# A change to a kernel

A Trainium2 kernel in Tile for eight cores. Each change is traced through the code before it is run; then its result is given, and at the end why.

## The inputs

From the reference program:

~~~python
kernel_name = 'mk_macaron_d1_jaxref_r8_138754'
~~~

The reference program's inputs, by name, type and shape, before any split over the cores:

~~~text
L0_attn_x: bfloat16 [2, 1024, 128]
L0_attn_Wq: bfloat16 [128, 128]
L0_attn_bq: bfloat16 [128]
L0_attn_Wk: bfloat16 [128, 1024]
L0_attn_bk: bfloat16 [1024]
L0_attn_Wv: bfloat16 [128, 1024]
L0_attn_bv: bfloat16 [1024]
L0_attn_Wo: bfloat16 [1024, 128]
L0_attn_bo: bfloat16 [128]
L0_attn_Wc: bfloat16 [8, 64]
L0_ffn_group_centroids: bfloat16 [8, 128]
L0_ffn_expert_centroids: bfloat16 [32, 128]
L0_ffn_bias: bfloat16 [32]
L0_ffn_wg: bfloat16 [32, 128, 256]
L0_ffn_wu: bfloat16 [32, 128, 256]
L0_ffn_wd: bfloat16 [32, 256, 128]
L0_ffn_sg: bfloat16 [128, 256]
L0_ffn_su: bfloat16 [128, 256]
L0_ffn_sd: bfloat16 [256, 128]
~~~

## The kernel

This version passes the check below.

~~~python
import contextlib
import numpy as np
import concourse.bass as bass
from concourse import mybir
F32 = mybir.dt.float32
BF = mybir.dt.bfloat16
AF = mybir.ActivationFunctionType
OP = mybir.AluOpType
AX = mybir.AxisListType
R8 = ("core_a", "core_b", "hbm")
GROUPS = [list(range(8))]
E, G, H, D = 32, 8, 256, 128
CAP = 320
def input_shard_spec():
    return {
        "L0_attn_x": (None, R8, None),
        "L0_attn_Wq": (None, R8),
        "L0_attn_bq": (R8,),
        "L0_attn_Wk": (None, R8),
        "L0_attn_Wv": (None, R8),
    }
def kernel(tc, ins, outs):
    nc = tc.nc
    st = contextlib.ExitStack()
    with st:
        st.enter_context(tc.manual_schedule(engines={mybir.EngineType.PE, mybir.EngineType.DVE}))
        clock = [0.0]
        chains = []
        def spawn(gen, delay=0.0):
            chains.append([clock[0] + delay, gen])
        nested = [False]
        def tick(dt):
            clock[0] += dt
            if nested[0]:
                return
            nested[0] = True
            due = [c for c in chains if c[0] <= clock[0]]
            for c in due:
                with tc.high_priority():
                    lat = next(c[1], None)
                if lat is None:
                    chains.remove(c)
                else:
                    c[0] = clock[0] + lat
            nested[0] = False
        def drain(gen):
            if nested[0]:
                for _ in gen:
                    pass
                chains[:] = [c for c in chains if c[1] is not gen]
            while any(c[1] is gen for c in chains):
                tick(0.25)
        cst = st.enter_context(tc.sbuf_pool(name="cst", bufs=1))
        sb = st.enter_context(tc.sbuf_pool(name="sb", bufs=1))
        ps = st.enter_context(tc.psum_pool(name="ps", bufs=1))
        dram = st.enter_context(tc.tile_pool(name="dram", bufs=3, space=bass.MemoryType.DRAM))
        def psA(name, shape=(128, 512), dt=F32):
            return ps.tile(list(shape), dt, name=name, tag="A", bufs=6)
        def psX(name, shape, dt=F32):
            return ps.tile(list(shape), dt, name=name, tag="X", bufs=2)
        def after(dmas, mm):
            for d in dmas:
                tc.add_manual_dep(d.ins, mm.ins.name, mybir.DependencyInfo(
                    mybir.DependencyClass.Sync, mybir.DependencyReason.DATA), reason="pace the weight loads")
        x_bf = cst.tile([128, 2, D], BF, name="x_bf")
        cent_bf = cst.tile([G + E, D], BF, name="cent_bf")
        sgu = cst.tile([128, 2, H], BF, name="sgu")
        bias_bf = cst.tile([128, E], BF, name="bias_bf")
        nc.sync.dma_start(out=x_bf[:], in_=ins["L0_attn_x"].rearrange("b p d -> p b d"))
        nc.scalar.dma_start(out=cent_bf[0:G, :], in_=ins["L0_ffn_group_centroids"][:, :])
        nc.sync.dma_start(out=cent_bf[G:, :], in_=ins["L0_ffn_expert_centroids"][:, :])
        nc.scalar.dma_start(out=bias_bf[:], in_=ins["L0_ffn_bias"][:].unsqueeze(0).broadcast_to([128, E]))
        nc.sync.dma_start(out=sgu[:, 0, :], in_=ins["L0_ffn_sg"][:, :])
        nc.sync.dma_start(out=sgu[:, 1, :], in_=ins["L0_ffn_su"][:, :])
        wg = cst.tile([128, E, H], BF, name="wg")
        wu = cst.tile([128, E, H], BF, name="wu")
        wd = cst.tile([128, E, 2, D], BF, name="wd")
        sd = cst.tile([128, 2, D], BF, name="sd")
        warm = cst.tile([128, 512], BF, name="warm")
        nc.vector.memset(warm[:], 0.0)
        dum = cst.tile([128, 1], F32, name="dum")
        nc.vector.memset(dum[:], 0.0)
        nc.scalar.activation(out=dum[:], in_=dum[:], func=AF.Silu)
        pwm = psA("pwm")
        def warmup(n):
            for _ in range(n):
                nc.tensor.matmul(pwm[:], lhsT=warm[:, 0:128], rhs=warm[:], start=True, stop=True)
        def wload(c0, c1):
            a = nc.sync.dma_start(out=wg[:, c0:c1, :], in_=ins["L0_ffn_wg"][c0:c1].rearrange("e d h -> d e h"))
            b = nc.sync.dma_start(out=wu[:, c0:c1, :], in_=ins["L0_ffn_wu"][c0:c1].rearrange("e d h -> d e h"))
            return [a, b]
        def wdload(c0, c1):
            return [nc.sync.dma_start(
                out=wd[:, c0:c1, :, :], in_=ins["L0_ffn_wd"][c0:c1].rearrange("e (p j) d -> p e j d", j=2))]
        wload(0, 2)
        wload(2, 4)
        wload(4, 8)
        nc.sync.dma_start(out=sd[:], in_=ins["L0_ffn_sd"].rearrange("(p j) d -> p j d", j=2))
        wload(8, 12)
        wload(12, 16)
        wload(16, 20)
        tab = np.zeros((8, 8, 128), np.float32)
        for r in range(8):
            tab[r, :r, :] = 1.0
        tabd = nc.inline_tensor(tab)
        rmask = cst.tile([8, 128], F32, name="rmask")
        pid = nc.sync.partition_id()
        nc.sync.dma_start(out=rmask[:], in_=tabd[bass.ds(pid, 1), :, :].rearrange("o k m -> (o k) m"))
        idb = cst.tile([128, 128], BF, name="idb")
        idf = cst.tile([128, 128], F32, name="idf")
        for t in (idb, idf):
            nc.gpsimd.memset(t[:], 0.0)
            nc.gpsimd.affine_select(out=t[:], in_=t[:], compare_op=OP.not_equal, fill=1.0, base=0,
                                    pattern=[[-1, 128]], channel_multiplier=1)
        cpow = cst.tile([128, 2], F32, name="cpow")
        nc.vector.memset(cpow[:], -0.5)
        ones_bf = cst.tile([128, 128], BF, name="ones_bf")
        nc.vector.memset(ones_bf[:], 1.0)
        ones8 = cst.tile([8, 128], F32, name="ones8")
        nc.vector.memset(ones8[:], 1.0)
        tri = cst.tile([128, 128], BF, name="tri")
        x0 = sb.tile([128, 2, D], F32, name="x0")
        def ln_stats(xt, bs, nm):
            n = len(bs)
            s6 = sb.tile([128, n, 6], F32, name="s6" + nm)
            mv = sb.tile([128, n, 2], F32, name="mv" + nm)
            rstd = sb.tile([128, n], F32, name="rstd" + nm)
            ve = sb.tile([128, n], F32, name="ve" + nm)
            for k, b in enumerate(bs):
                nc.vector.bn_stats(out=s6[:, k, :], in_=xt[:, b, :])
            for k, b in enumerate(bs):
                nc.vector.bn_aggr(out=mv[:, k, :], in_=s6[:, k, :])
            nc.vector.tensor_scalar(out=ve[:], in0=mv[:, :, 1], scalar1=1e-5, scalar2=None, op0=OP.add)
            nc.gpsimd.tensor_tensor(out=rstd[:], in0=ve[:], in1=cpow[:, 0:n], op=OP.pow)
            return mv, rstd
        ch = cst.tile([128, G + E], BF, name="ch")
        cl = cst.tile([128, G + E], BF, name="cl")
        def centroids():
            n = G + E
            c6 = sb.tile([n, 6], F32, name="c6")
            cmv = sb.tile([n, 2], F32, name="cmv")
            cn = sb.tile([n, D], F32, name="cn")
            css = sb.tile([n, 1], F32, name="css")
            crn = sb.tile([n, 1], F32, name="crn")
            nc.vector.bn_stats(out=c6[:], in_=cent_bf[:])
            nc.vector.bn_aggr(out=cmv[:], in_=c6[:])
            nc.vector.scalar_tensor_tensor(out=css[:], in0=cmv[:, 0:1], scalar=cmv[:, 0:1], in1=cmv[:, 1:2], op0=OP.mult, op1=OP.add)
            nc.vector.tensor_scalar(out=css[:], in0=css[:], scalar1=float(D), scalar2=1e-24, op0=OP.mult, op1=OP.max)
            nc.gpsimd.tensor_tensor(out=crn[:], in0=css[:], in1=cpow[0:n, 0:1], op=OP.pow)
            yield
            nc.vector.tensor_scalar(out=cn[:], in0=cent_bf[:], scalar1=cmv[:, 0:1], scalar2=crn[:], op0=OP.subtract, op1=OP.mult)
            pc = psA("pc", [128, n])
            nc.tensor.transpose(pc[:], cn[:], idf[0:n, 0:n])
            nc.scalar.copy(out=ch[:], in_=pc[:])
            nc.vector.tensor_tensor(out=cl[:], in0=pc[:], in1=ch[:], op=OP.subtract)
        class Moe:
            def __init__(self, xt, bs, nm, n_early, n_pe, chunks, prior=None, src=None):
                self.n_pe, self.chunks = n_pe, chunks
                self.xt, self.bs, self.nm, self.n_early, self.prior = xt, bs, nm, n_early, prior
                self.src = xt if src is None else src
                self.n = len(bs)
                self.slow = 1.0
                self.ngated = 0
                self.W = 128 * self.n
                self.misc = psA
                self.acc = {}
                self.nacc = {b: 0 for b in bs}
            def stats(self):
                nm, n, W, xt = self.nm, self.n, self.W, self.src
                self.mv, self.rstd = ln_stats(xt, self.bs, nm)
                if xt is x_bf:
                    pr = psA("pr" + nm, [128, n, 128], BF)
                    for k, b in enumerate(self.bs):
                        nc.tensor.transpose(pr[:, k, :], xt[:, b, :], idb[:])
                    self.sT = [sb.tile([128, W], BF, name="xr" + nm)]
                    nc.scalar.copy(out=self.sT[0][:], in_=pr[:].rearrange("p k t -> p (k t)"))
            def normed(self):
                nm, n, W, xt, mv, rstd = self.nm, self.n, self.W, self.src, self.mv, self.rstd
                raw = xt is x_bf
                dt = BF if raw else F32
                xh = sb.tile([128, n, D], dt, name="xh" + nm)
                for k, b in enumerate(self.bs):
                    nc.vector.tensor_scalar(out=xh[:, k, :], in0=xt[:, b, :], scalar1=mv[:, k, 0:1],
                                            scalar2=rstd[:, k:k + 1], op0=OP.subtract, op1=OP.mult)
                self.xh = xh
            def turned(self):
                nm, n, W, xh = self.nm, self.n, self.W, self.xh
                raw = self.src is x_bf
                dt = BF if raw else F32
                ident = idb if raw else idf
                self.xT = sb.tile([128, W], BF, name="xT" + nm)
                pT = psA("pT" + nm, [128, n, 128], dt)
                for k in range(n):
                    nc.tensor.transpose(pT[:, k, :], xh[:, k, :], ident[:])
                pTf = pT[:].rearrange("p k t -> p (k t)")
                nc.scalar.copy(out=self.xT[:], in_=pTf)
                if not raw:
                    xTl = sb.tile([128, W], BF, name="xTl" + nm)
                    nc.vector.tensor_tensor(out=xTl[:], in0=pTf, in1=self.xT[:], op=OP.subtract)
                    self.sT = [self.xT, xTl]
            def inverse(self):
                nm, n, mv, rstd = self.nm, self.n, self.mv, self.rstd
                raw = self.src is x_bf
                n2 = sb.tile([128, n], F32, name="n2" + nm)
                self.inv = sb.tile([128, n], F32, name="inv" + nm)
                nc.vector.tensor_tensor(out=n2[:], in0=rstd[:], in1=rstd[:], op=OP.mult)
                nc.vector.scalar_tensor_tensor(out=n2[:], in0=n2[:], scalar=float(D), in1=mv[:, :, 1], op0=OP.mult, op1=OP.mult)
                nc.vector.tensor_scalar(out=n2[:], in0=n2[:], scalar1=1e-24, scalar2=None, op0=OP.max)
                nc.gpsimd.tensor_tensor(out=self.inv[:], in0=n2[:], in1=cpow[:, 0:n], op=OP.pow)
                if raw:
                    nc.gpsimd.tensor_tensor(out=self.inv[:], in0=self.inv[:], in1=rstd[:], op=OP.mult)
            def scores(self):
                nm, n = self.nm, self.n
                psc = self.misc("psc" + nm, [128, n, G + E])
                for k in range(n):
                    pairs = [(self.sT[0], ch), (self.sT[0], cl)] + [(t, ch) for t in self.sT[1:]]
                    for q, (t, c) in enumerate(pairs):
                        nc.tensor.matmul(psc[:, k, :], lhsT=t[:, k * 128:(k + 1) * 128], rhs=c[:],
                                         start=(q == 0), stop=(q == len(pairs) - 1))
                self.psc = psc
            def select(self):
                nm, n, sc = self.nm, self.n, self.psc
                t8 = sb.tile([128, n, 8], F32, name="t8" + nm)
                pen = sb.tile([128, n, G], F32, name="pen" + nm)
                bp = sb.tile([128, n, E], F32, name="bp" + nm)
                mk = sb.tile([128, n, E], F32, name="mk" + nm)
                e8 = sb.tile([128, n, 8], F32, name="e8" + nm)
                msk = sb.tile([128, n, E], BF, name="msk" + nm)
                self.msk = msk
                for k in range(n):
                    nc.vector.max(out=t8[:, k, :], in_=sc[:, k, 0:G])
                for k in range(n):
                    nc.vector.tensor_scalar(out=pen[:, k, :], in0=sc[:, k, 0:G], scalar1=t8[:, k, 3:4], scalar2=-1e9,
                                            op0=OP.is_lt, op1=OP.mult)
                for k in range(n):
                    nc.vector.tensor_tensor(
                        out=bp[:, k, :].rearrange("p (g q) -> p g q", q=4),
                        in0=bias_bf[:].rearrange("p (g q) -> p g q", q=4),
                        in1=pen[:, k, :].unsqueeze(2).broadcast_to([128, G, 4]), op=OP.add)
                for k in range(n):
                    nc.vector.scalar_tensor_tensor(out=mk[:, k, :], in0=sc[:, k, G:], scalar=self.inv[:, k:k + 1],
                                                   in1=bp[:, k, :], op0=OP.mult, op1=OP.add)
                for k in range(n):
                    nc.vector.max(out=e8[:, k, :], in_=mk[:, k, :])
                for k in range(n):
                    nc.vector.tensor_scalar(out=msk[:, k, :], in0=mk[:, k, :], scalar1=e8[:, k, 3:4], scalar2=None, op0=OP.is_ge)
                self.mk, self.e8 = mk, e8
            def count(self):
                nm, n, msk, mk, e8 = self.nm, self.n, self.msk, self.mk, self.e8
                pct = self.misc("pct" + nm, [1, n * E])
                mm = nc.tensor.matmul(pct[:], lhsT=ones_bf[:, 0:1], rhs=msk[:].rearrange("p k e -> p (k e)"), start=True, stop=True)
                if self is A:
                    after(wdload(12, 16) + wdload(0, 4), mm)
                cnt = sb.tile([1, n * E], F32, name="cnt" + nm)
                self.cnts = sb.tile([8, n * E], F32, name="cnts" + nm)
                nc.vector.tensor_copy(out=cnt[:], in_=pct[:])
                with tc.collective(replica_groups=GROUPS, shared_outs=[self.cnts[:]], sems=1) as cc:
                    (recv,) = cc.sems
                    inc = cc.remote_dma_broadcast_einops(self.cnts[:], cnt[:], remote_sem=recv, repeat="R p f -> S (R p) f")
                    cc.wait_inc(recv, inc, acquire=[self.cnts[:]])
                nb = sb.tile([128, n], F32, name="nb" + nm)
                nc.gpsimd.tensor_scalar(out=nb[:], in0=e8[:, :, 0], scalar1=-0.5, scalar2=None, op0=OP.mult)
                th = sb.tile([128, n, E], F32, name="th" + nm)
                for k in range(n):
                    nc.scalar.activation(out=th[:, k, :], in_=mk[:, k, :], func=AF.Tanh, scale=0.5, bias=nb[:, k:k + 1])
                om = sb.tile([128, n, E], F32, name="om" + nm)
                self.exs = sb.tile([128, n, E], F32, name="exs" + nm)
                nc.gpsimd.tensor_scalar(out=om[:], in0=th[:], scalar1=-1.0, scalar2=1.0, op0=OP.mult, op1=OP.add)
                nc.gpsimd.tensor_scalar(out=th[:], in0=th[:], scalar1=1.0, scalar2=None, op0=OP.add)
                yield 1.4
                nc.vector.reciprocal(out=om[:], in_=om[:])
                nc.gpsimd.tensor_tensor(out=th[:], in0=th[:], in1=om[:], op=OP.mult)
                nc.gpsimd.tensor_tensor(out=self.exs[:], in0=th[:], in1=msk[:], op=OP.mult)
                yield 1.0
                self.den = sb.tile([128, n], F32, name="den" + nm)
                nc.vector.tensor_reduce(out=self.den[:], in_=self.exs[:], axis=AX.X, op=OP.add)
                nc.vector.reciprocal(out=self.den[:], in_=self.den[:])
            def position(self):
                nm, n, W = self.nm, self.n, self.W
                pos = self.misc("pos" + nm, [128, n, E])
                for k, b in enumerate(self.bs):
                    mms = [(tri[:], self.msk[:, k, :]), (rmask[:], self.cnts[:, k * E:(k + 1) * E])]
                    if b == 1:
                        first = self.cnts[:, 0:E] if n == 2 else self.prior.cnts[:, 0:E]
                        mms.append((ones8[:], first))
                    for q, (l, r) in enumerate(mms):
                        self.pos_mm = nc.tensor.matmul(pos[:, k, :], lhsT=l, rhs=r, start=(q == 0), stop=(q == len(mms) - 1))
                self.pos = pos
                if self is A:
                    after(wdload(16, 20) + wdload(4, 8) + wdload(8, 12), self.pos_mm)
            def weigh(self):
                nm, n, pos = self.nm, self.n, self.pos
                fl = lambda t: t[:].rearrange("p k e -> p (k e)")
                den = self.den
                gk = sb.tile([128, n, E], F32, name="gk" + nm)
                gate = sb.tile([128, n, E], BF, name="gate" + nm)
                nc.vector.scalar_tensor_tensor(out=fl(gk), in0=fl(pos), scalar=float(CAP), in1=fl(self.exs), op0=OP.is_lt, op1=OP.mult)
                nc.vector.tensor_tensor(out=gate[:], in0=gk[:], in1=den[:].unsqueeze(2).broadcast_to([128, n, E]), op=OP.mult)
                self.gate = gate
            def gates(self):
                nm, n, W, gate = self.nm, self.n, self.W, self.gate
                e0, nk = self.n_early, self.n_pe
                self.gb = sb.tile([128, E, W], BF, name="gb" + nm, tag="gb%d" % n, bufs=3 - n)
                per = 512 // W
                for e in range(e0, e0 + nk, per):
                    pg = psA("pgb", [128, per, W])
                    for k in range(per):
                        for t in range(n):
                            nc.tensor.matmul(pg[:, k, t * 128:(t + 1) * 128],
                                             lhsT=gate[:, t, e + k:e + k + 1].broadcast_to([128, 128]), rhs=idb[:], start=True, stop=True)
                    nc.scalar.copy(out=self.gb[:, e:e + per, :], in_=pg[:])
                pgt = self.misc("pgt" + nm, [E, n, 128], BF)
                for k in range(n):
                    nc.tensor.transpose(pgt[:, k, :], gate[:, k, :], idb[:])
                gT = sb.tile([E, W], BF, name="gT" + nm)
                nc.vector.tensor_copy(out=gT[:], in_=pgt[:].rearrange("e k t -> e (k t)"))
                gd = dram.tile([E, W], BF, name="gd" + nm)
                nc.sync.dma_start(out=gd[:], in_=gT[:])
                reads = []
                for c, step in self.chunks:
                    reads.append(nc.sync.dma_start(out=self.gb[:, c:c + step, :],
                                      in_=gd[c:c + step, :].unsqueeze(0).broadcast_to([128, step, W])))
                if self is A:
                    after(wload(22, 24) + wdload(20, 24) + wload(24, 28) + wdload(24, 28)
                          + wload(28, 32) + wdload(28, 32), reads[0])
            def up(self, es, c0, c1, evac_u=False):
                w = c1 - c0
                m = len(es)
                N = m * 2 * w
                pgt = psA("pg")
                put = psA("pu")
                pg = pgt[:, 0:N].rearrange("p (e j t) -> p e j t", e=m, j=2)
                pu = put[:, 0:N].rearrange("p (e j t) -> p e j t", e=m, j=2)
                gated = es[0] is not None and es[0] >= self.n_early
                xg = None
                if gated:
                    xg = sb.tile([128, m, w], BF, name="xg", bufs=6)
                    e0 = es[0]
                    eng = nc.vector if self.ngated < 2 else nc.gpsimd
                    self.ngated += 1
                    eng.tensor_tensor(out=xg[:], in0=self.xT[:, c0:c1].unsqueeze(1).broadcast_to([128, m, w]),
                                            in1=self.gb[:, e0:e0 + m, c0:c1], op=OP.mult)
                for k, e in enumerate(es):
                    wv_ = (sgu[:, 0, :] if e is None else wg[:, e, :]).rearrange("p (q j) -> p j q", j=2)
                    for j in range(2):
                        nc.tensor.matmul(pg[:, k, j, :], lhsT=wv_[:, j, :], rhs=self.xT[:, c0:c1], start=True, stop=True)
                for k, e in enumerate(es):
                    wv_ = (sgu[:, 1, :] if e is None else wu[:, e, :]).rearrange("p (q j) -> p j q", j=2)
                    for j in range(2):
                        self.last = nc.tensor.matmul(pu[:, k, j, :], lhsT=wv_[:, j, :],
                                                     rhs=(xg[:, k, :] if gated else self.xT[:, c0:c1]), start=True, stop=True)
                def post():
                    s = sb.tile([128, 512], BF, name="s", bufs=4)
                    nc.scalar.activation(out=s[:, 0:N], in_=pgt[:, 0:N], func=AF.Silu)
                    if es[0] is None or gated:
                        h = sb.tile([128, 512], BF, name="h", bufs=6)
                    else:
                        h = sb.tile([128, 512], BF, name="hraw", bufs=20)
                    uin = put
                    if evac_u:
                        uin = sb.tile([128, 512], BF, name="u", bufs=4)
                        nc.scalar.copy(out=uin[:, 0:N], in_=put[:, 0:N])
                    nc.vector.tensor_tensor(out=h[:, 0:N], in0=s[:, 0:N], in1=uin[:, 0:N], op=OP.mult)
                    return h[:, 0:N].rearrange("p (e j t) -> p e j t", e=m, j=2)
                return post
            def gate_h(self, es, h, c0, c1):
                w = c1 - c0
                m = len(es)
                if True:
                    hg = sb.tile([128, m, 2, w], BF, name="hg", bufs=4)
                    for k, e in enumerate(es):
                        nc.vector.tensor_tensor(out=hg[:, k], in0=h[:, k],
                                                in1=self.gb[:, e, c0:c1].unsqueeze(1).broadcast_to([128, 2, w]), op=OP.mult)
                    return hg
            def down(self, es, h, c0, c1):
                w = c1 - c0
                for k, e in enumerate(es):
                    for j in range(2):
                        wj = sd[:, j, :] if e is None else wd[:, e, j, :]
                        for t in range(w // 128):
                            b = self.bs[c0 // 128 + t]
                            if b not in self.acc:
                                self.acc[b] = psX("acc" + self.nm, [128, 128])
                            n = self.nacc[b]
                            mm = nc.tensor.matmul(self.acc[b][:], lhsT=h[:, k, j, t * 128:(t + 1) * 128], rhs=wj,
                                             start=(n == 0), stop=(n == 2 * (E + 1) - 1))
                            self.nacc[b] += 1
                            self.last = mm
            def finish(self, b, xo):
                nc.vector.scalar_tensor_tensor(out=xo, in0=self.acc[b][:], scalar=0.5, in1=self.xt[:, b, :], op0=OP.mult, op1=OP.add)
            def chain(self):
                slow = self.slow
                self.stats()
                yield 1.1 * slow
                self.normed()
                yield 0.25 * slow
                self.turned()
                self.inverse()
                yield 0.6 * slow
                yield from self.routing()
            def routing(self):
                self.scores()
                yield 0.2
                self.select()
                yield 1.6 * self.slow
                yield from self.count()
                yield 1.2 * self.slow
                self.position()
                yield 0.25
                self.weigh()
                yield 0.4
                self.gates()
        x1 = sb.tile([128, 2, D], F32, name="x1")
        NA = 12
        NJ = 20
        A = Moe(x0, [0, 1], "a", n_early=NA, n_pe=8, chunks=[(0, 4), (4, 8), (20, 4), (24, 8)], src=x_bf)
        class Stream:
            def __init__(self):
                self.wait, self.acts, self.nu = [], [], 0
            def act(self, lag):
                while len(self.wait) > lag:
                    M, es, post, c0, c1, keep = self.wait.pop(0)
                    h = post()
                    if keep is not None:
                        keep(es, h)
                    else:
                        self.acts.append((M, es, h, c0, c1))
            def downs(self, lag):
                while len(self.acts) > lag:
                    M, es, h, c0, c1 = self.acts.pop(0)
                    M.down(es, h, c0, c1)
                    for b in M.bs:
                        if M.nacc.get(b) == 2 * (E + 1):
                            del M.nacc[b]
                            M.done(b)
                    tick(0.26 if len(es) * (c1 - c0) > 128 else 0.13)
            def unit(self, M, es, c0, c1, keep=None, dt=0.53):
                self.nu += 1
                post = M.up(es, c0, c1, evac_u=(self.nu % 2 == 0))
                self.wait.append((M, es, post, c0, c1, keep))
                tick(dt)
                self.act(1)
            def early(self, M, lst, n, c0, c1):
                for _ in range(min(n, len(lst))):
                    es, h = lst.pop(0)
                    self.acts.append((M, es, M.gate_h(es, h, c0, c1), c0, c1))
            def flush(self):
                self.act(0)
                yield 0.9
                while self.acts:
                    self.downs(len(self.acts) - 1)
                    yield 0.1
        warmup(18)
        A.stats()
        cen = centroids()
        next(cen)
        warmup(4)
        A.normed()
        A.turned()
        for _ in cen:
            pass
        A.inverse()
        nc.gpsimd.tensor_copy(out=x0[:], in_=x_bf[:])
        nc.gpsimd.affine_select(out=tri[:], in_=ones_bf[:], compare_op=OP.is_gt, fill=0.0, base=0,
                                pattern=[[1, 128]], channel_multiplier=-1)
        S = Stream()
        early = [[], []]
        def keep_a(es, h):
            for b in range(2):
                early[b].append((es, h[:, :, :, b * 128:(b + 1) * 128]))
        S.unit(A, [None], 0, 256)
        spawn(A.routing())
        tick(0)
        for e in range(NA):
            S.unit(A, [e], 0, 256, keep=keep_a, dt=0.7)
            if e == 7:
                after(wload(20, 22), A.last)
        while not hasattr(A, "gb"):
            tick(0.25)
        for e in range(NA, NJ):
            S.unit(A, [e], 0, 256)
            if e >= NA + 2:
                for b in range(2):
                    S.early(A, early[b], 1, b * 128, (b + 1) * 128)
            S.downs(4)
        wk = cst.tile([128, 128], BF, name="wk")
        wv = cst.tile([128, 128], BF, name="wv")
        wq = cst.tile([128, 16], BF, name="wq")
        bq = cst.tile([128, 2], BF, name="bq")
        wo = cst.tile([128, 8, D], BF, name="wo")
        bvT = cst.tile([128, 8], BF, name="bvT")
        bo = cst.tile([1, D], BF, name="bo")
        wcbd = cst.tile([128, 128], BF, name="wcbd")
        kw = cst.tile([128, 128], BF, name="kw")
        wqp = cst.tile([128, 2, 128], BF, name="wqp")
        bqp = cst.tile([128, 2], F32, name="bqp")
        kb = cst.tile([128, 1], F32, name="kb")
        bob = cst.tile([128, D], F32, name="bob")
        vsb = cst.tile([128, 16, 2, 65], BF, name="vsb")
        onef = cst.tile([1, 128], F32, name="onef")
        nc.gpsimd.memset(wcbd[:], 0.0)
        nc.gpsimd.memset(bq[:], 0.0)
        def attn_loads(mm):
            def ld(**kw):
                after([nc.sync.dma_start(**kw)], mm)
            with nc.allow_non_contiguous_dma(reason="small weights"):
                ld(out=wk[:], in_=ins["L0_attn_Wk"][:, :])
                ld(out=wv[:], in_=ins["L0_attn_Wv"][:, :])
                ld(out=wq[:], in_=ins["L0_attn_Wq"][:, :])
                ld(out=wo[:], in_=ins["L0_attn_Wo"].rearrange("(r k) d -> k r d", k=128))
                ld(out=bvT[:], in_=ins["L0_attn_bv"].rearrange("(r k) -> k r", k=128))
                ld(out=bo[:], in_=ins["L0_attn_bo"][:].unsqueeze(0))
                for h in range(2):
                    ld(out=wcbd[64 * h:64 * h + 64, 32 * h:32 * h + 8], in_=ins["L0_attn_Wc"].rearrange("d l -> l d"))
                    ld(out=bq[32 * h:32 * h + 8, h:h + 1], in_=ins["L0_attn_bq"][8 * h:8 * h + 8].unsqueeze(1))
        def attn_setup():
            nc.gpsimd.memset(wqp[:], 0.0)
            nc.gpsimd.memset(vsb[:, :, :, 64:65], 1.0)
            nc.gpsimd.memset(kb[:], 0.0)
            nc.gpsimd.memset(onef[:], 1.0)
            for h in range(2):
                nc.gpsimd.tensor_copy(out=wqp[:, h, 32 * h:32 * h + 8], in_=wq[:, 8 * h:8 * h + 8])
            nc.gpsimd.tensor_copy(out=bqp[:], in_=bq[:])
            pw = psA("pw", [128, 128], BF)
            nc.tensor.transpose(pw[:], wk[:], idb[:])
            wkT = sb.tile([128, 128], BF, name="wkT")
            nc.scalar.copy(out=wkT[:], in_=pw[:])
            yield 0.6
            pk = psA("pk", [128, 128])
            nc.tensor.matmul(pk[:], lhsT=wkT[:], rhs=wcbd[:], start=True, stop=True)
            nc.scalar.copy(out=kw[:], in_=pk[:])
            yield 0.3
            pb = psA("pb", [1, 128])
            for r in range(8):
                nc.tensor.matmul(pb[:], lhsT=bvT[:, r:r + 1], rhs=wo[:, r, :], start=(r == 0), stop=(r == 7))
            br = sb.tile([1, 128], F32, name="br")
            nc.vector.tensor_tensor(out=br[:], in0=pb[:], in1=bo[:], op=OP.add)
            yield 0.6
            pbb = psA("pbb", [128, 128])
            nc.tensor.matmul(pbb[:], lhsT=onef[:], rhs=br[:], start=True, stop=True)
            nc.scalar.copy(out=bob[:], in_=pbb[:])
        hT = [cst.tile([128, 128], BF, name=f"hT{b}") for b in range(2)]
        hA = [cst.tile([128, 8, 128], BF, name=f"hA{b}") for b in range(2)]
        x1b = sb.tile([128, 2, D], F32, name="x1b")
        def gather_h(b):
            A.finish(b, x1[:, b, :])
            mv, rstd = ln_stats(x1, [b], f"h{b}")
            yield 1.9
            xh = sb.tile([128, D], BF, name="xhb", bufs=2)
            nc.vector.tensor_scalar(out=xh[:], in0=x1[:, b, :], scalar1=mv[:, 0, 0:1],
                                    scalar2=rstd[:, 0:1], op0=OP.subtract, op1=OP.mult)
            yield 0.25
            pT = psA("pTb", [128, 128], BF)
            nc.tensor.transpose(pT[:], xh[:], idb[:])
            nc.vector.tensor_copy(out=hT[b][:], in_=pT[:])
            with tc.collective(replica_groups=GROUPS, shared_outs=[hA[b][:]], sems=1) as cc:
                (recv,) = cc.sems
                inc = cc.remote_dma_broadcast_einops(hA[b][:], hT[b][:], remote_sem=recv, repeat="R p f -> S p R f")
                cc.wait_inc(recv, inc, acquire=[hA[b][:]])
        gather = [gather_h(b) for b in range(2)]
        A.done = lambda b: spawn(gather[b])
        attn_loads(A.last)
        for b in range(2):
            c0, c1 = b * 128, (b + 1) * 128
            for e in range(NJ, E, 2):
                S.unit(A, [e, e + 1], c0, c1)
                S.early(A, early[b], 2 if e == NJ + 2 else 1, c0, c1)
                S.downs(3)
                if b == 1 and e == NJ + 4:
                    spawn(attn_setup())
            S.early(A, early[b], 99, c0, c1)
        qm = [cst.tile([128, 8, 2, 128], BF, name=f"qm{b}") for b in range(2)]
        kt = [cst.tile([128, 1024], BF, name=f"kt{b}") for b in range(2)]
        yT = [cst.tile([128, 1024], BF, name=f"yT{b}") for b in range(2)]
        yTr = [cst.tile([128, 8, 128], BF, name=f"yTr{b}") for b in range(2)]
        def proj(b, c):
            hf = hA[b][:].rearrange("p r t -> p (r t)")
            cs = slice(c * 512, (c + 1) * 512)
            for h in range(2):
                pq = psA("pq")
                nc.tensor.matmul(pq[:], lhsT=wqp[:, h, :], rhs=hf[:, cs], start=True, stop=True)
                qo = qm[b][:, c * 4:c * 4 + 4, h, :]
                qi = pq[:].rearrange("p (i t) -> p i t", i=4)
                if h == 0 and b == 0 and c == 0:
                    nc.scalar.activation(out=qo, in_=qi, func=AF.Identity, bias=bqp[:, h:h + 1])
                else:
                    nc.vector.tensor_scalar(out=qo, in0=qi, scalar1=bqp[:, h:h + 1], scalar2=None, op0=OP.add)
                yield 0.5
            pkk = psA("pkk")
            nc.tensor.matmul(pkk[:], lhsT=kw[:], rhs=hf[:, cs], start=True, stop=True)
            if b == 0 and c == 0:
                nc.scalar.activation(out=kt[b][:, cs], in_=pkk[:], func=AF.Identity, bias=kb[:])
            else:
                nc.vector.tensor_scalar(out=kt[b][:, cs], in0=pkk[:], scalar1=kb[:], scalar2=None, op0=OP.add)
            yield 0.5
            pv = psA("pv", [128, 4, 2, 64])
            for jj in range(4):
                j8 = c * 4 + jj
                nc.tensor.matmul(pv[:, jj, :, :].rearrange("p h l -> p (h l)"), lhsT=hf[:, j8 * 128:(j8 + 1) * 128],
                                 rhs=wv[:], start=True, stop=True)
            nc.vector.tensor_copy(out=vsb[:, b * 8 + c * 4:b * 8 + c * 4 + 4, :, 0:64], in_=pv[:])
        def attend(b, then, mids):
            blocks = [(i, j) for i in range(8) for j in range(i + 1)]
            where = {}
            todo = [0, 2, 4, 6]
            late = []
            def finish(i):
                while len(late) >= 2:
                    drain(late[0])
                if i == 2:
                    while fl in [c[1] for c in chains] or S.acts:
                        tick(0.1)
                    tick(0.1)
                pyx = psX("py", [128, 512])
                py = pyx[:, 0:260].rearrange("p (g c) -> p g c", g=4)
                for k in range(2):
                    for h in range(2):
                        for j in range(i + k + 1):
                            pt, q = where[i + k, j]
                            nc.tensor.matmul(py[:, 2 * k + h, :], lhsT=pt[:, q, h, :], rhs=vsb[:, b * 8 + j, h, :],
                                             start=(j == 0), stop=(j == i + k))
                rs = sb.tile([128, 4], F32, name="rs", bufs=3)
                nc.vector.reciprocal(out=rs[:], in_=py[:, :, 64])
                ys = sb.tile([128, 4, 64], BF, name="ys", bufs=3)
                nc.vector.tensor_tensor(out=ys[:], in0=py[:, :, 0:64], in1=rs[:].unsqueeze(2).broadcast_to([128, 4, 64]), op=OP.mult)
                def turn():
                    pyt = pyx[:, 264:392].bitcast(BF)
                    for k in range(2):
                        nc.tensor.transpose(pyt[:, k * 128:(k + 1) * 128], ys[:, 2 * k:2 * k + 2, :].rearrange("p h l -> p (h l)"), idb[:])
                    nc.vector.tensor_copy(out=yT[b][:, i * 128:(i + 2) * 128], in_=pyt)
                    late.pop(0)
                    if i == 6:
                        spawn(then)
                        yield 0
                    yield from ()
                late.append(turn())
                spawn(late[-1], 1.1)
                tick(0.18 * (i + 2))
            nch = len(blocks) // 2
            LAG = 4
            for c in range(nch + LAG):
                if c < nch:
                    blk = blocks[c * 2:(c + 1) * 2]
                    pS = psA("pS", [128, 2, 256])
                    pt = sb.tile([128, 2, 2, 128], BF, name="pt", bufs=16)
                    for q, (i, j) in enumerate(blk):
                        where[i, j] = (pt, q)
                        nc.tensor.matmul(pS[:, q, :], lhsT=kt[b][:, j * 128:(j + 1) * 128],
                                         rhs=qm[b][:, i, :, :].rearrange("p h t -> p (h t)"), start=True, stop=True)
                    nc.scalar.activation(out=pt[:].rearrange("p n h t -> p n (h t)"), in_=pS[:], func=AF.Exp, scale=0.125)
                    for q, (i, j) in enumerate(blk):
                        if i == j:
                            nc.gpsimd.affine_select(out=pt[:, q, :, :], in_=pt[:, q, :, :], compare_op=OP.is_ge, fill=0.0,
                                                    base=0, pattern=[[0, 2], [1, 128]], channel_multiplier=-1)
                    tick(0.27)
                if c in mids:
                    mids[c]()
                done = (c - LAG + 1) * 2
                while todo and (todo[0] + 2) * (todo[0] + 3) // 2 <= done:
                    finish(todo.pop(0))
        def exchange_y(b):
            with tc.collective(replica_groups=GROUPS, shared_outs=[yTr[b][:]], sems=1) as cc:
                (recv,) = cc.sems
                inc = cc.remote_dma_broadcast_einops(yTr[b][:], yT[b][:].rearrange("p (s f) -> p s f", s=8), remote_sem=recv,
                                                     rearrange="R p S f -> S p R f")
                cc.wait_inc(recv, inc, acquire=[yTr[b][:]])
        x2 = sb.tile([128, 2, D], F32, name="x2")
        def out_proj(b):
            pa = psA("pao", [128, 128])
            for r in range(8):
                nc.tensor.matmul(pa[:], lhsT=yTr[b][:, r, :], rhs=wo[:, r, :], start=(r == 0), stop=(r == 7))
            return pa
        x3 = sb.tile([128, 2, D], BF, name="x3")
        xall = [cst.tile([128, 8, 128], BF, name=f"xall{b}") for b in range(2)]
        NE = [16, 16]
        CH = [(24, 4), (0, 4), (28, 4), (4, 4), (8, 8)]
        C = [Moe(x2, [0], "c", n_early=NE[0], n_pe=8, chunks=CH)]
        C[0].slow = 1.2
        C.append(Moe(x2, [1], "d", n_early=NE[1], n_pe=8, chunks=CH, prior=C[0]))
        C[1].slow = 1.5
        def prep(b):
            exchange_y(b)
            nc.gpsimd.tensor_tensor(out=x1b[:, b, :], in0=x1[:, b, :], in1=bob[:], op=OP.add)
            yield 2.6
            pa = out_proj(b)
            yield 0.5
            nc.vector.tensor_tensor(out=x2[:, b, :], in0=pa[:], in1=x1b[:, b, :], op=OP.add)
            yield from C[b].chain()
        def second():
            yield from proj(0, 1)
            while gather[1] in [c[1] for c in chains] or S.acts:
                yield 0.5
            yield 2.6
            yield from proj(1, 0)
            yield from proj(1, 1)
        prep0, prep1 = prep(0), prep(1)
        drain(gather[0])
        fl = S.flush()
        spawn(fl)
        tick(0)
        nc.scalar.activation(out=dum[:], in_=dum[:], func=AF.Exp)
        for _ in proj(0, 0):
            pass
        sec = second()
        spawn(sec)
        attend(0, prep0, {})
        drain(sec)
        attend(1, prep1, {})
        def emit_out(b):
            with tc.collective(replica_groups=GROUPS, shared_outs=[xall[b][:]], sems=1) as cc:
                (recv,) = cc.sems
                inc = cc.remote_dma_broadcast_einops(xall[b][:], x3[:, b, :], remote_sem=recv, repeat="R p f -> S p R f")
                cc.wait_inc(recv, inc, acquire=[xall[b][:]])
            nc.sync.dma_start(out=outs[0][b].rearrange("(r p) d -> p r d", r=8), in_=xall[b][:])
        for M, b in ((C[0], 0), (C[1], 1)):
            M.done = lambda b, M=M: (M.finish(b, x3[:, b, :]), emit_out(b))
        nc_early = [[], []]
        for b in range(2):
            M = C[b]
            while not hasattr(M, "mk"):
                tick(0.25)
            lst = nc_early[b]
            keep = lambda es, h, lst=lst: lst.append((es, h))
            S.unit(M, [None], 0, 128)
            for e in range(0, M.n_early, 2):
                S.unit(M, [e, e + 1], 0, 128, keep=keep)
                S.downs(max(0, 2 - e // 2))
            while not hasattr(M, "gb"):
                tick(0.25)
            for e in range(M.n_early, E, 2):
                S.unit(M, [e, e + 1], 0, 128)
                if e >= M.n_early + 6:
                    S.early(M, lst, 1 if e < M.n_early + 10 else 2, 0, 128)
                S.downs(3)
            while lst:
                S.early(M, lst, 1, 0, 128)
                S.downs(3)
        for _ in S.flush():
            pass
~~~

## The check

Each version is built for the chip and then run in the instruction-level simulator with its race detector on. The run must end, and the outputs must be finite and agree with the reference within bounds. A version can fail by a data race, a semaphore race, a deadlock, NaN or inf, wrong values, a read of memory that it has not written, or a refusal by the build. The simulator fills memory that was never written with NaN and refuses most reads of bytes that still belong to an earlier tile. Tile gives a tile its slot at its first write; tiles of one tag take their slots in the order in which the code first writes them, while other ready work may be reordered; a deadlock over slots is found when the kernel is built.

## Change 1, to the kernel above

~~~diff
--- before.py
+++ after.py
@@ -498,6 +498,8 @@
         bob = cst.tile([128, D], F32, name="bob")
         vsb = cst.tile([128, 16, 2, 65], BF, name="vsb")
         onef = cst.tile([1, 128], F32, name="onef")
+        onec = cst.tile([128, 1], F32, name="onec")
+        nc.gpsimd.memset(onec[:], 1.0)
         nc.gpsimd.memset(wcbd[:], 0.0)
         nc.gpsimd.memset(bq[:], 0.0)
         def attn_loads(mm):
@@ -599,6 +601,51 @@
                 nc.tensor.matmul(pv[:, jj, :, :].rearrange("p h l -> p (h l)"), lhsT=hf[:, j8 * 128:(j8 + 1) * 128],
                                  rhs=wv[:], start=True, stop=True)
             nc.vector.tensor_copy(out=vsb[:, b * 8 + c * 4:b * 8 + c * 4 + 4, :, 0:64], in_=pv[:])
+        rsall = [cst.tile([128, 16], F32, name=f"rsall{b}") for b in range(2)]
+        def guard(b):
+            cl = sb.tile([128, 16], F32, name=f"cl{b}")
+            ok = sb.tile([128, 1], F32, name=f"ok{b}")
+            nok = sb.tile([1, 1], mybir.dt.int32, name=f"nok{b}")
+            nc.vector.tensor_scalar(out=cl[:], in0=rsall[b][:], scalar1=1e-30, scalar2=1e20, op0=OP.max, op1=OP.min)
+            nc.vector.scalar_tensor_tensor(out=cl[:], in0=cl[:], scalar=1.0, in1=rsall[b][:], op0=OP.mult, op1=OP.is_equal,
+                                           accum_out=ok[:])
+            yield 0.4
+            bank = psA("pn")
+            pn = bank[0:1, 511:512]
+            nc.tensor.matmul(pn, lhsT=ok[:], rhs=onec[:], start=True, stop=True)
+            nc.vector.tensor_copy(out=nok[:], in_=pn)
+            yield 0.4
+            rv = nc.values_load(nok[0:1, 0:1])
+            with tc.If(rv < 4096):
+                attend_max(b, bank)
+        def attend_max(b, bank):
+            pS, pT, pym, pyt = bank[:, 0:128], bank[:, 128:192].bitcast(BF), bank[:, 192:257], bank[:, 260:324].bitcast(BF)
+            for i in range(8):
+                n = (i + 1) * 128
+                ym = sb.tile([128, 2, 64], BF, name="ym")
+                for h in range(2):
+                    sS = sb.tile([128, 1024], F32, name="sS")
+                    for c in range(0, n, 128):
+                        nc.tensor.matmul(pS, lhsT=qm[b][:, i, h, :], rhs=kt[b][:, c:c + 128], start=True, stop=True)
+                        nc.vector.tensor_copy(out=sS[:, c:c + 128], in_=pS)
+                    nc.gpsimd.affine_select(out=sS[:, n - 128:n], in_=sS[:, n - 128:n], compare_op=OP.is_ge, fill=-3e38, base=0,
+                                            pattern=[[-1, 128]], channel_multiplier=1)
+                    mx = sb.tile([128, 1], F32, name="mx")
+                    sm = sb.tile([128, 1], F32, name="sm")
+                    nc.vector.tensor_reduce(out=mx[:], in_=sS[:, 0:n], axis=AX.X, op=OP.max)
+                    nc.vector.tensor_scalar(out=sS[:, 0:n], in0=sS[:, 0:n], scalar1=mx[:], scalar2=None, op0=OP.subtract)
+                    pm = sb.tile([128, 1024], BF, name="pm")
+                    nc.scalar.activation(out=pm[:, 0:n], in_=sS[:, 0:n], func=AF.Exp, scale=0.125)
+                    ptm = sb.tile([128, 8, 128], BF, name="ptm")
+                    for j in range(i + 1):
+                        nc.tensor.transpose(pT, pm[:, j * 128:(j + 1) * 128], idb[:])
+                        nc.vector.tensor_copy(out=ptm[:, j, :], in_=pT)
+                    for j in range(i + 1):
+                        nc.tensor.matmul(pym, lhsT=ptm[:, j, :], rhs=vsb[:, b * 8 + j, h, :], start=(j == 0), stop=(j == i))
+                    nc.vector.reciprocal(out=sm[:], in_=pym[:, 64:65])
+                    nc.vector.tensor_scalar(out=ym[:, h, :], in0=pym[:, 0:64], scalar1=sm[:], scalar2=None, op0=OP.mult)
+                nc.tensor.transpose(pyt, ym[:].rearrange("p h l -> p (h l)"), idb[:])
+                nc.vector.tensor_copy(out=yT[b][:, i * 128:(i + 1) * 128], in_=pyt)
         def attend(b, then, mids):
             blocks = [(i, j) for i in range(8) for j in range(i + 1)]
             where = {}
@@ -619,10 +666,10 @@
                             pt, q = where[i + k, j]
                             nc.tensor.matmul(py[:, 2 * k + h, :], lhsT=pt[:, q, h, :], rhs=vsb[:, b * 8 + j, h, :],
                                              start=(j == 0), stop=(j == i + k))
-                rs = sb.tile([128, 4], F32, name="rs", bufs=3)
-                nc.vector.reciprocal(out=rs[:], in_=py[:, :, 64])
+                rs = rsall[b][:, 2 * i:2 * i + 4]
+                nc.vector.reciprocal(out=rs, in_=py[:, :, 64])
                 ys = sb.tile([128, 4, 64], BF, name="ys", bufs=3)
-                nc.vector.tensor_tensor(out=ys[:], in0=py[:, :, 0:64], in1=rs[:].unsqueeze(2).broadcast_to([128, 4, 64]), op=OP.mult)
+                nc.vector.tensor_tensor(out=ys[:], in0=py[:, :, 0:64], in1=rs.unsqueeze(2).broadcast_to([128, 4, 64]), op=OP.mult)
                 def turn():
                     pyt = pyx[:, 264:392].bitcast(BF)
                     for k in range(2):
@@ -630,6 +677,7 @@
                     nc.vector.tensor_copy(out=yT[b][:, i * 128:(i + 2) * 128], in_=pyt)
                     late.pop(0)
                     if i == 6:
+                        yield from guard(b)
                         spawn(then)
                         yield 0
                     yield from ()
~~~

### Trace

1. The hunks, in order.
 - Hunk 1 adds `onec` [128,1] F32 in `cst` and a GpSimd memset to 1.0.
 - Hunk 2 adds `rsall[b]` [128,16] F32 and `guard(b)` (tiles `cl{b}`, `ok{b}`, `nok{b}`, one tag-A bank `pn`, a register load and a `tc.If`). It also adds `attend_max(b, bank)`, with single-slot tags `ym`, `sS`, `mx`, `sm`, `pm`, `ptm` and four regions of that bank.
 - Hunk 3 replaces the rotating `rs` tile by `rsall[b][:, 2*i:2*i+4]`.
 - Hunk 4 runs `yield from guard(b)` before `spawn(then)` in the turn with `i == 6`.

2. `onec`: its only writer is the memset, traced long before the guard, and its only reader is the `pn` matmul. Both operands `ok` and `onec` are F32 in SBUF with K=128, and the output is one element on partition 0. Legal and written.

3. `rsall`: `todo = [0, 2, 4, 6]` gives slices 0:4, 4:8, 8:12 and 12:16. All 16 columns are written before the guard, because the guard runs in the turn of `i == 6`, after `finish(6)` wrote columns 12:16. The broadcast `rs.unsqueeze(2)` is still [128,4,64]. Removing the three-slot rotation removes only waits for slot reuse; the columns are disjoint. No fault.

4. What does the guard count? `cl` clamps each reciprocal to [1e-30, 1e20], and `is_equal` then yields 1 for an unchanged value. With the accumulator summing, `ok` is at most 16 per partition and `pn` is at most 128*16 = 2048. The test is `rv < 4096`, so it holds for every input and the branch is always taken. Is that a fault in the result? Only if `attend_max` disagrees with the fast path. An accumulator that folded otherwise would only select between two writers of the same `yT`. So the recomputation must be checked as live code.

5. The scores. The fast path puts keys on partitions: `lhsT=kt`, `rhs=qm`, keep where t - p >= 0. The new one has `lhsT=qm[b][:, i, h, :]`, `rhs=kt[b][:, c:c + 128]`, so queries are on partitions and keys on columns. The mask covers columns n-128:n with `pattern=[[-1, 128]], channel_multiplier=1`, keeping p - col >= 0, which is the same causal set.
 - For i=0, n=128: one chunk, which is the diagonal. For i=3, n=512: chunks 0, 128, 256, 384. For i=7, n=1024: eight chunks, filling `sS` exactly.
 - Columns from n on are neither written nor read in that trip.

6. Does the fill overflow? -3e38 minus `mx` stays finite for ordinary scores, and Exp of 0.125 times it is 0. Each row has its diagonal key, so the maximum is real and the row sum is at least about 1. The reciprocal is finite. The scale 0.125 equals the fast path's, and subtracting a row maximum leaves the normalised quotient unchanged.

7. The values. `pm` blocks transpose to [key, query] in `ptm[:, j, :]`; `pym` accumulates `ptm` against `vsb[:, b * 8 + j, h, :]`, 65 columns whose last is the 1.0 set by `attn_setup`. Column 64 is the denominator. `ym` is [128,2,64], and its transpose lands in `yT[b][:, i*128:(i+1)*128]` with rows in (h l) order, as in `turn`. The values agree up to BF16 rounding.

8. The bank. In F32 columns: `pS` 0:128, `pT` 128:192 (128 BF16), `pym` 192:257, `pyt` 260:324 (128 BF16), `pn` 511. All lie inside one 2 KiB bank without overlap. Could a `start=True` clear the bits of an open group? The Trainium skill (PSUM) says that such a matmul clears the written bits of the whole bank in the quadrants it writes, and that narrow transposes do likewise. In the code all transposes of a head are in one loop, and the `pym` loop follows with nothing between; the PE order is fixed by `manual_schedule`. No foreign start falls within a group.

9. Could the PE write that bank while VectorE reads another region of it? The accesses are to one tile in one bank, and same-bank accesses by two engines within a tensor are serialised by the tracker. `pS` is rewritten at c=128 only after the copy of c=0. The BF16 transposes start on a 4-byte word and have 128 elements, so they write whole words. GpSimd touches only `sS` in SBUF. Closed.

10. Engine legality: `nok` is int32 in SBUF, copied by VectorE from PSUM F32, one PSUM input. `reciprocal` and `tensor_scalar` read `pym` as the only PSUM tensor with `sm` a pointer scalar in SBUF. Transposes keep BF16 to BF16 with `idb`. No narrow write by VectorE or ScalarE goes to PSUM.

11. Space. The total must be formed, with tiles rounded to 32 bytes.
 - `cst` before the change: weights `wg`, `wu`, `wd` 49152; other early tiles 5952; attention tiles 9184; `hT`, `hA`, `qm`, `kt`, `yT`, `yTr`, `xall` 29184. Together 93472.
 - `sb`: `x0` to `x3` 4608; statistics 672; centroids 640; routing 4672 + 2*2656; `gb` 32768; `xg`, `s`, `h`, `hraw`, `u`, `hg` 41984; `wkT`, `br`, `xhb` 1280; `rs`, `ys` 1632; `pt` 16384. Together 109952. The sum is 203424.
 - Growth: `sS` 4096, `pm` 2048, `ptm` 2048, `ym` 256, `mx`+`sm` 64, `cl` 128, `ok`+`nok` 128, `rsall` 128, `onec` 32, less `rs` 96: 8832. The new sum is 212256.
 - The Trainium skill (SBUF) gives about 208 KiB usable, 212992 bytes. 736 bytes remain. It fits, narrowly; small reserved constants could take part of that.

12. Slots and deadlock. `pn` takes one of six tag-A slots and is released after the last use in the branch. Inside the branch every tag has one slot, and each reuse follows readers traced earlier: `sS` of h=1 waits for the Exp of h=0, `ptm` for the `pym` matmuls. No reader of an old tile comes after the writer of its successor. The branch body contains no yield, so no other chain's code falls into it. The X-bank `pyx` was last read by the copy in `turn`, before the guard. No cycle.

13. Generators. `late.pop(0)` stands before the guard, so `finish` never drains this chain by mistake. The guard yields 0.4 twice and then `spawn(then)` runs; `while not hasattr(M, "mk"): tick(0.25)` keeps ticking until `then` proceeds. `rv` is loaded after the `nok` copy, which Tile orders.

14. Ordering with the exchange: `yT[b]` is rewritten in the branch, and `exchange_y(b)` is traced only after `spawn(then)`. The broadcast therefore reads the branch's values, and the write-after-write against `turn` is on VectorE in program order with tracking. All cores take the same branch and no collective lies inside it, so no semaphore count of a collective changes.

15. Weighing. No certain fault was found. The constant 4096 forces the recomputation, which is costly but equivalent. The first risk is the 736-byte margin of step 11; the second is runtime control flow under manual scheduling, which the printed lines do not show to fail. The riskiest new access is the shared bank with `pym` accumulating, closed by the separate transpose loop before it. The forecast is a pass.

Verdict before the run: it passes the check (chance of passing: 64 in 100).

### Result

The version passed the check.

## Why change 1 passed

A near version deadlocked:

~~~text
concourse.bass_interp.DeadlockException: Deadlock detected!
Tile pSm_2338 (needed by I-2335, BassTileConditionalBlock from kernel.py::618) is waiting for a slot of tag 'A' of pool 'ps' (bufs=6); only 1 of that tag's slots is held (by pu_2319), but this control-flow block can't start until as many are free as its body uses.
If the tiles on a line above must be live at the same time, raise bufs= for their tag or give some of them another tag.
Core 0, ins I-3013, InstTensorTensor from kernel.py::363 deadlocked waiting for instruction I-2335, BassTileConditionalBlock from kernel.py::618 to start in instruction I-3013
[cut]
~~~

From that version to this one:

~~~diff
--- before.py
+++ after.py
@@ -611,12 +611,14 @@
                                            accum_out=ok[:])
             yield 0.4
-            pn = psA("pn", [1, 1])
-            nc.tensor.matmul(pn[:], lhsT=ok[:], rhs=onec[:], start=True, stop=True)
-            nc.vector.tensor_copy(out=nok[:], in_=pn[:])
+            bank = psA("pn")
+            pn = bank[0:1, 511:512]
+            nc.tensor.matmul(pn, lhsT=ok[:], rhs=onec[:], start=True, stop=True)
+            nc.vector.tensor_copy(out=nok[:], in_=pn)
             yield 0.4
             rv = nc.values_load(nok[0:1, 0:1])
             with tc.If(rv < 4096):
-                attend_max(b)
-        def attend_max(b):
+                attend_max(b, bank)
+        def attend_max(b, bank):
+            pS, pT, pym, pyt = bank[:, 0:128], bank[:, 128:192].bitcast(BF), bank[:, 192:257], bank[:, 260:324].bitcast(BF)
             for i in range(8):
                 n = (i + 1) * 128
@@ -624,9 +626,7 @@
                 for h in range(2):
                     sS = sb.tile([128, 1024], F32, name="sS")
-                    for c in range(0, n, 512):
-                        w = min(512, n - c)
-                        pS = psA("pSm")
-                        nc.tensor.matmul(pS[:, 0:w], lhsT=qm[b][:, i, h, :], rhs=kt[b][:, c:c + w], start=True, stop=True)
-                        nc.vector.tensor_copy(out=sS[:, c:c + w], in_=pS[:, 0:w])
+                    for c in range(0, n, 128):
+                        nc.tensor.matmul(pS, lhsT=qm[b][:, i, h, :], rhs=kt[b][:, c:c + 128], start=True, stop=True)
+                        nc.vector.tensor_copy(out=sS[:, c:c + 128], in_=pS)
                     nc.gpsimd.affine_select(out=sS[:, n - 128:n], in_=sS[:, n - 128:n], compare_op=OP.is_ge, fill=-3e38, base=0,
                                             pattern=[[-1, 128]], channel_multiplier=1)
@@ -637,16 +637,14 @@
                     pm = sb.tile([128, 1024], BF, name="pm")
                     nc.scalar.activation(out=pm[:, 0:n], in_=sS[:, 0:n], func=AF.Exp, scale=0.125)
-                    pym = psX("pym", [128, 65])
+                    ptm = sb.tile([128, 8, 128], BF, name="ptm")
                     for j in range(i + 1):
-                        pT = psA("pTm", [128, 128], BF)
-                        nc.tensor.transpose(pT[:], pm[:, j * 128:(j + 1) * 128], idb[:])
-                        ptm = sb.tile([128, 128], BF, name="ptm", bufs=2)
-                        nc.vector.tensor_copy(out=ptm[:], in_=pT[:])
-                        nc.tensor.matmul(pym[:], lhsT=ptm[:], rhs=vsb[:, b * 8 + j, h, :], start=(j == 0), stop=(j == i))
+                        nc.tensor.transpose(pT, pm[:, j * 128:(j + 1) * 128], idb[:])
+                        nc.vector.tensor_copy(out=ptm[:, j, :], in_=pT)
+                    for j in range(i + 1):
+                        nc.tensor.matmul(pym, lhsT=ptm[:, j, :], rhs=vsb[:, b * 8 + j, h, :], start=(j == 0), stop=(j == i))
                     nc.vector.reciprocal(out=sm[:], in_=pym[:, 64:65])
                     nc.vector.tensor_scalar(out=ym[:, h, :], in0=pym[:, 0:64], scalar1=sm[:], scalar2=None, op0=OP.mult)
-                pyt = psX("pytm", [128, 128], BF)
-                nc.tensor.transpose(pyt[:], ym[:].rearrange("p h l -> p (h l)"), idb[:])
-                nc.vector.tensor_copy(out=yT[b][:, i * 128:(i + 1) * 128], in_=pyt[:])
+                nc.tensor.transpose(pyt, ym[:].rearrange("p h l -> p (h l)"), idb[:])
+                nc.vector.tensor_copy(out=yT[b][:, i * 128:(i + 1) * 128], in_=pyt)
         def attend(b, then, mids):
             blocks = [(i, j) for i in range(8) for j in range(i + 1)]
~~~

The place that could break is the `tc.If` block's start. The near version's message gives the rule: a control-flow block cannot start until as many slots of a tag are free as its body uses. There the body created `pSm` and `pTm` in tag 'A' (six slots). One slot was held by `pu_2319`, and the block I-2335 could not start.

The holder could not let go. `unit` emits `up`, then `tick(dt)`, which can run `guard` before `post` reads `put` with VectorE. I-3013, an InstTensorTensor waiting for I-2335, is likely that read; with DVE in manual order it stands behind the block. The block waits for the slot and the slot's reader waits for the block.

In this version `bank = psA("pn")` is first written by the `pn` matmul, outside the block, so it needs only one free slot of 'A' there. `pS`, `pT`, `pym` and `pyt` are views of it, so the body asks for no PSUM slot and `pu` may stay live. Its SBUF tags (`ym`, `sS`, `mx`, `sm`, `pm`, `ptm`) are used nowhere else. Accumulation in the shared bank stays right because the `pym` loop follows all the transposes, which would otherwise clear its written bits (Trainium skill, PSUM).

On a chip. No chip run of this version is shown, and a pass in the simulator leaves that open.

The trace in hindsight. The forecast was right. Step 8 closed the bank's accumulation hazard. Step 12 came nearest to the real risk: it saw one 'A' slot taken by `pn` and followed the reuse of the branch's single-slot SBUF tags. It did not test when a block may start, nor that a `pu` of a pending unit can be held across it, so "No cycle" rested on reuse inside the body and on the release of `pyx` alone. The byte sums recount: 93472, 109952 and 8832. Step 4 recounts too: at most 2048, so the branch always runs. The pass settles, for the simulator, step 11's narrow margin and step 15's doubt about control flow under manual scheduling.

To carry over. When a Tile conditional is added among interleaved chains, list the slots its body takes per tag, and check that as many stay free beside the tiles of that tag that are held by a reader placed after the block on an engine in manual order. Scratch first written before the block and viewed inside it takes no slot there.
